# A change to a kernel

A Trainium2 kernel in Tile for eight cores. Each change is traced through the code before it is run; then its result is given, and at the end why.

## The inputs

From the reference program:

~~~python
kernel_name = 'mk_sandwich_d2_jaxref_r4_734202'
~~~

The reference program's inputs, by name, type and shape, before any split over the cores:

~~~text
L0_attn_x: bfloat16 [4, 1024, 256]
L0_attn_Wq: bfloat16 [256, 256]
L0_attn_Wk: bfloat16 [256, 256]
L0_attn_Wv: bfloat16 [256, 256]
L0_ffn_theta: bfloat16 [256, 256]
L0_ffn_phi: bfloat16 [256, 256]
L0_ffn_theta_noise: bfloat16 [256, 256]
L0_ffn_phi_noise: bfloat16 [256, 256]
L1_attn_w_qkv: bfloat16 [3, 16, 16, 256]
L1_attn_w_o: bfloat16 [256, 256]
L1_ffn_w1_w: bfloat16 [1024, 256]
L1_ffn_w1_s: bfloat16 [1024]
L1_ffn_w2_w: bfloat16 [1024, 256]
L1_ffn_w2_s: bfloat16 [1024]
L1_ffn_h1_w: bfloat16 [1024, 1024]
L1_ffn_h1_s: bfloat16 [1024]
L1_ffn_h2_w: bfloat16 [1024, 1024]
L1_ffn_h2_s: bfloat16 [1024]
L1_ffn_w3_w: bfloat16 [256, 1024]
L1_ffn_w3_s: bfloat16 [256]
~~~

## The kernel

This version passes the check below. Lines that stand in the diff are not repeated here, as marked.

~~~python
import math
import ml_dtypes
import numpy as np
# ... lines 4 to 10 stand in the diff
ALU = mybir.AluOpType
AX = mybir.AxisListType
GROUPS = [list(range(8))]
EPS = 1e-5
ALL8 = ("core_a", "core_b", "hbm")
def input_shard_spec():
    return {
        "L0_attn_x": (("core_a", "core_b"), None, None),
        "L1_ffn_w1_w": (ALL8, None),
        "L1_ffn_w2_w": (ALL8, None),
        "L1_ffn_h1_w": (ALL8, None),
        "L1_ffn_h2_w": (ALL8, None),
# ... lines 23 to 29 stand in the diff
        own = i[None, :] <= i[:, None]
        oth = (i[None, :] <= i[:, None]) if j == 1 else (i[None, :] < i[:, None])
        t[j, :, 128:256] = np.where(own, 0.0, -1e30)
        t[j, :, 256:384] = np.where(oth, 0.0, -1e30)
        q = np.arange(64)
# ... lines 35 to 48 stand in the diff
    V, S, P, G, D = nc.vector, nc.scalar, nc.tensor, nc.gpsimd, nc.sync
    with (
        tc.sbuf_pool(name="cst", bufs=1) as cst,
        tc.sbuf_pool(name="wk", bufs=2) as wk,
        tc.psum_pool(name="ps", bufs=1) as ps,
    ):
        def psA(shape, dt=F32, name="pa"):
# ... lines 56 to 86 stand in the diff
        D.dma_start(out=w12_n[:, 1], in_=ins["L1_ffn_w2_w"][:])
        h_n = cst.tile([128, 2, 1024], BF, name="h_n")
        D.dma_start(out=h_n[:, 0], in_=ins["L1_ffn_h1_w"][:])
        D.dma_start(out=h_n[:, 1], in_=ins["L1_ffn_h2_w"][:])
        w3_n = load("w3_n", ins["L1_ffn_w3_w"].rearrange("(b p) i -> p b i", p=128), [128, 2, 128], D)
        scal = cst.tile([128, 4, 8], F32, name="scal")
        for n, k in enumerate(["w1_s", "w2_s", "h1_s", "h2_s"]):
# ... lines 94 to 178 stand in the diff
            for db in range(2):
                P.matmul(out=pA[:], lhsT=wqkT[:, 0, db, 128 * ib:128 * (ib + 1)], rhs=wqkT[:, 1, db], start=db == 0, stop=db == 1)
            S.mul(out=A[:, ib], in_=pA[:], mul=1.0 / 16)
        GT = cst.tile([128, 2, 512], BF, name="GT")
        for jb in range(2):
# ... lines 184 to 215 stand in the diff
            for s in range(2):
                for k in range(2):
                    P.matmul(out=sp[:, s, 0:nk], lhsT=GT[:, k, 128 * t:128 * (t + 1)], rhs=xnT[:, k, s, 0:nk], start=k == 0, stop=k == 1)
                    if k == 0:
                        P.matmul(out=sp[:, s, nk - 128:nk], lhsT=ident, rhs=mbias[s], start=False, stop=False, skip_group_check=True)
            nm = wk.tile([128, 1], F32, name="nm")
            V.tensor_reduce(out=nm[:], in_=sp[:, :, 0:nk], axis=AX.XY, op=ALU.max, negate=True)
            pr = wk.tile([128, 2, 512], BF, name="pr")
            sm = wk.tile([128, 1], F32, name="sm")
            S.activation(out=pr[:, :, 0:nk], in_=sp[:, :, 0:nk], func=ACT.Exp, bias=nm[:], accum_out=sm[:])
            prT = wk.tile([128, 2, 4, 128], BF, name="prT")
            for s in range(2):
                transpose_group([pr[:, s, 128 * w:128 * (w + 1)] for w in range(t + 1)], prT[:, s, 0:t + 1], V if s else S)
            U = wk.tile([128, 2, 128], BF, name="U")
            pu = psA([128, 2, 128], name="pu")
            for db in range(2):
                for s in range(2):
# ... lines 233 to 336 stand in the diff
            for k in range(2):
                P.matmul(out=p1[:], lhsT=wall[:, r, k], rhs=x3T[:, k], start=k == 0, stop=k == 1)
            for k in range(2):
                P.matmul(out=p2[:], lhsT=wall[:, r, 2 + k], rhs=x3T[:, k], start=k == 0, stop=k == 1)
            a = wk.tile([128, 512], F32, name="silu", tag="f2k", bufs=4)
            S.activation(out=a[:], in_=p1[:], func=ACT.Silu, scale=scal[:, 0, r:r + 1])
            V.scalar_tensor_tensor(out=hs[0][:, r], in0=p2[:], scalar=scal[:, 1, r:r + 1], in1=a[:], op0=ALU.mult, op1=ALU.mult)
        for n in range(2):
            for r in range(8):
# ... lines 346 to 372 stand in the diff
~~~

## The check

Each version is built for the chip and then run in the instruction-level simulator with its race detector on. The run must end, and the outputs must be finite and agree with the reference within bounds. A version can fail by a data race, a semaphore race, a deadlock, NaN or inf, wrong values, a read of memory that it has not written, or a refusal by the build. The simulator fills memory that was never written with NaN and refuses most reads of bytes that still belong to an earlier tile. Tile gives a tile its slot at its first write; tiles of one tag take their slots in the order in which the code first writes them, while other ready work may be reordered; a deadlock over slots is found when the kernel is built.

## Change 1, to the kernel above

~~~diff
--- before.py
+++ after.py
@@ -4,7 +4,6 @@
 import concourse.bass as bass
 import concourse.tile as tile
 from concourse import mybir
-from concourse.libnrt import PhysicalAddress, get_dma_mask_from_physical, logical_to_physical_core_id
 BF = mybir.dt.bfloat16
 F32 = mybir.dt.float32
 ACT = mybir.ActivationFunctionType
@@ -23,7 +22,7 @@
         "L1_ffn_w3_w": (None, ALL8),
     }
 def const_table():
-    t = np.zeros((2, 128, 128 * 3 + 64), np.float32)
+    t = np.zeros((2, 128, 128 * 3 + 64 + 8), np.float32)
     i = np.arange(128)
     for j in range(2):
         t[j, :, 0:128] = np.eye(128)
@@ -35,14 +34,8 @@
         k = np.arange(64)
         t[j, 0:64, 384:448] = k[:, None] <= q[None, :]
         t[j, 64:128, 384:448] = (k[:, None] <= q[None, :]) if j == 1 else (k[:, None] < q[None, :])
+        t[j, :, 448:456] = i[:, None] // 16 == np.arange(8)[None, :]
     return t.astype(ml_dtypes.bfloat16)
-def send_plan(arm, to_rank):
-    me = arm.logical
-    rank = me % 8
-    dst = logical_to_physical_core_id(me - rank + to_rank(rank), arm.node_id_4, trn_type="TRN2")
-    src = int(arm) % 128
-    pa = PhysicalAddress.from_phys(dst)
-    return rank, pa.pnc, pa.rid, get_dma_mask_from_physical(src, dst)
 def kernel(tc, ins, outs):
     nc = tc.nc
     out = outs[0]
@@ -56,31 +49,38 @@
             return ps.tile(shape, dt, name=name, tag="pa", bufs=4)
         def psS(shape, dt=F32, name="pS"):
             return ps.tile(shape, dt, name=name, tag="pS", bufs=2)
-        jd = D.partition_id() % 2
+        def copy(eng, out, in_):
+            (eng.copy if eng is S else eng.tensor_copy)(out=out, in_=in_)
+        pid_d = D.partition_id()
+        jd = pid_d % 2
+        pid_v = V.partition_id()
         ctab = nc.inline_tensor(const_table(), name="ctab")
         x_src = ins["L0_attn_x"][0].rearrange("(w p two) d -> two p w d", p=128, two=2)
         xb = cst.tile([128, 2, 4, 256], BF, name="xb")
         D.dma_start(out=xb[:, 0], in_=x_src[bass.ds(jd, 1)].rearrange("o p w d -> (o p) w d"))
         D.dma_start(out=xb[:, 1], in_=x_src[bass.ds(1 - jd, 1)].rearrange("o p w d -> (o p) w d"))
-        C = cst.tile([128, 448], BF, name="C")
+        C = cst.tile([128, 456], BF, name="C")
         D.dma_start(out=C[:], in_=ctab[bass.ds(jd, 1)].rearrange("o p c -> (o p) c"))
         ident = C[:, 0:128]
         mbias = [C[:, 128:256], C[:, 256:384]]
         mask01 = C[:, 384:448]
+        hmask = C[:, 448:456]
         def load(nm, src, shape, eng, dt=BF):
             t = cst.tile(shape, dt, name=nm)
             eng.dma_start(out=t[:], in_=src)
             return t
-        wqk_n = cst.tile([128, 2, 2, 256], BF, name="wqk_n")
+        e0 = cst.tile([128, 4096], BF, name="e0", tag="hs1")
+        e1 = cst.tile([128, 4096], BF, name="e1", tag="hs0")
+        wqk_n = e1[:, 0:1024].rearrange("p (n b d) -> p n b d", n=2, b=2)
         S.dma_start(out=wqk_n[:, 0], in_=ins["L0_attn_Wq"].rearrange("(b p) d -> p b d", p=128))
         S.dma_start(out=wqk_n[:, 1], in_=ins["L0_attn_Wk"].rearrange("(b p) d -> p b d", p=128))
-        wv = load("wv", ins["L0_attn_Wv"].rearrange("(b p) d -> p b d", p=128), [128, 2, 256], S)
-        ang = cst.tile([128, 2, 2, 512], BF, name="ang")
-        G.dma_start(out=ang[:, 0, 0], in_=ins["L0_ffn_theta"].rearrange("(b p) d -> p b d", p=128))
-        G.dma_start(out=ang[:, 0, 1], in_=ins["L0_ffn_theta_noise"].rearrange("(b p) d -> p b d", p=128))
-        G.dma_start(out=ang[:, 1, 0], in_=ins["L0_ffn_phi"].rearrange("(b p) d -> p b d", p=128))
-        G.dma_start(out=ang[:, 1, 1], in_=ins["L0_ffn_phi_noise"].rearrange("(b p) d -> p b d", p=128))
-        wqkv_n = load("wqkv_n", ins["L1_attn_w_qkv"].rearrange("q h k m -> (q h k) m").rearrange("(b p) m -> p b m", p=128), [128, 6, 256], D)
+        ang = [cst.tile([128, 2, 512], BF, name=f"ang{n}") for n in range(2)]
+        for n, (a, b) in enumerate([("theta", "theta_noise"), ("phi", "phi_noise")]):
+            (G if n == 0 else S).dma_start(out=ang[n][:, 0], in_=ins["L0_ffn_" + a].rearrange("(b p) d -> p b d", p=128))
+            (G if n == 0 else S).dma_start(out=ang[n][:, 1], in_=ins["L0_ffn_" + b].rearrange("(b p) d -> p b d", p=128))
+        wv_n = load("wv_n", ins["L0_attn_Wv"].rearrange("(b p) d -> p b d", p=128), [128, 2, 256], S)
+        wqkv_n = e1[:, 2048:3584].rearrange("p (b m) -> p b m", b=6)
+        D.dma_start(out=wqkv_n, in_=ins["L1_attn_w_qkv"].rearrange("q h k m -> (q h k) m").rearrange("(b p) m -> p b m", p=128))
         wo_n = load("wo_n", ins["L1_attn_w_o"].rearrange("(b p) d -> p b d", p=128), [128, 2, 256], D)
         w12_n = cst.tile([128, 2, 256], BF, name="w12_n")
         D.dma_start(out=w12_n[:, 0], in_=ins["L1_ffn_w1_w"][:])
@@ -94,85 +94,67 @@
             G.dma_start(out=scal[:, n], in_=ins["L1_ffn_" + k].rearrange("(b p) -> p b", p=128))
         s3 = cst.tile([128, 2], F32, name="s3")
         G.dma_start(out=s3[:], in_=ins["L1_ffn_w3_s"].rearrange("(b p) -> p b", p=128))
-        gat = cst.tile([128, 8, 4, 256], BF, name="gat")
-        G.memset(gat[:], 0.0)
-        vpad = cst.tile([128, 8, 16, 32], BF, name="vpad")
-        G.memset(vpad[:], 0.0)
-        ones = cst.tile([128, 2, 32], BF, name="ones")
-        G.memset(ones[:], 0.0)
-        G.memset(ones[:, 0, 0:16], 1.0)
-        G.memset(ones[:, 1, 16:32], 1.0)
-        S.preload_act_table_set("trig_and_small")
+        epsb = cst.tile([128, 1], F32, name="epsb")
+        V.memset(epsb[:], EPS)
         csT = cst.tile([128, 2, 512], BF, name="csT")
         MAGIC = 12582912.0
+        S.preload_act_table_set("silu_and_others")
         for n in range(2):
+            E = G if n == 0 else V
             a = wk.tile([128, 512], F32, name="ang_a", tag="f2k", bufs=4)
-            G.tensor_tensor(out=a[:], in0=ang[:, n, 0], in1=ang[:, n, 1], op=ALU.add)
+            u = wk.tile([128, 512], F32, name="ang_u", tag="f2k", bufs=4)
+            E.tensor_tensor(out=a[:], in0=ang[n][:, 0], in1=ang[n][:, 1], op=ALU.add)
+            E.tensor_scalar(out=a[:], in0=a[:], scalar1=1.0 / (2 * math.pi), scalar2=0.25 if n == 0 else 0.0, op0=ALU.mult, op1=ALU.add)
+            E.tensor_scalar(out=u[:], in0=a[:], scalar1=MAGIC, scalar2=-MAGIC, op0=ALU.add, op1=ALU.add)
+            E.tensor_tensor(out=a[:], in0=a[:], in1=u[:], op=ALU.subtract)
             if n == 0:
-                G.tensor_scalar(out=a[:], in0=a[:], scalar1=math.pi / 2, scalar2=None, op0=ALU.add)
-            u = wk.tile([128, 512], F32, name="ang_u", tag="f2k", bufs=4)
-            G.tensor_scalar(out=u[:], in0=a[:], scalar1=1.0 / (2 * math.pi), scalar2=MAGIC, op0=ALU.mult, op1=ALU.add)
-            G.tensor_scalar(out=u[:], in0=u[:], scalar1=-MAGIC, scalar2=-2 * math.pi, op0=ALU.add, op1=ALU.mult)
-            G.tensor_tensor(out=a[:], in0=a[:], in1=u[:], op=ALU.add)
-            G.tensor_scalar(out=a[:], in0=a[:], scalar1=-3.1415925, scalar2=3.1415925, op0=ALU.max, op1=ALU.min)
-            S.activation(out=u[:], in_=a[:], func=ACT.Sin)
-            G.tensor_scalar(out=csT[:, :, 256 * n:256 * (n + 1)], in0=u[:].rearrange("p (b o) -> p b o", b=2),
-                            scalar1=-1.0 if n == 0 else 0.0, scalar2=None, op0=ALU.add)
-        S.preload_act_table_set("natural_log_exp_and_others")
-        epsb = cst.tile([128, 1], F32, name="epsb")
-        V.memset(epsb[:], EPS)
-        def rstd_of(mv, n, name, eps=True):
-            r = wk.tile([128, n], F32, name="rstd_" + name, tag="rstd", bufs=6)
-            S.activation(out=r[:], in_=mv, func=ACT.Ln, bias=epsb[:] if eps else 0.0)
+                S.activation(out=u[:], in_=a[:], func=ACT.Sin, scale=6.283185)
+                G.tensor_scalar(out=csT[:, :, 0:256], in0=u[:].rearrange("p (b o) -> p b o", b=2), scalar1=-1.0, scalar2=None, op0=ALU.add)
+            else:
+                S.activation(out=csT[:, :, 256:512], in_=a[:].rearrange("p (b o) -> p b o", b=2), func=ACT.Sin, scale=6.283185)
+        def mean_var(src, mv):
+            st = wk.tile([128, 6], F32, name="st", tag="st", bufs=6)
+            V.bn_stats(out=st[:], in_=src)
+            V.bn_aggr(out=mv, in_=st[:])
+        def rstd_of(var, n, eps=True):
+            r = wk.tile([128, n], F32, name="rstd", tag="rstd", bufs=6)
+            S.activation(out=r[:], in_=var, func=ACT.Ln, bias=epsb[:] if eps else 0.0)
             S.activation(out=r[:], in_=r[:], func=ACT.Exp, scale=-0.5)
             return r
-        def stats(src, name):
-            st = wk.tile([128, 6], F32, name="st_" + name, tag="st", bufs=6)
-            V.bn_stats(out=st[:], in_=src)
-            return st
-        def ln_tile(src, dst, name):
-            st = stats(src, name)
-            mv = wk.tile([128, 2], F32, name="mv_" + name, tag="mv", bufs=6)
-            V.bn_aggr(out=mv[:], in_=st[:])
-            r = rstd_of(mv[:, 1:2], 1, name)
-            V.tensor_scalar(out=dst, in0=src, scalar1=mv[:, 0:1], scalar2=r[:], op0=ALU.subtract, op1=ALU.mult)
-        def post_ln(src, res, dst, name, var_extra=None):
-            st = stats(src, name)
-            mv = wk.tile([128, 2], F32, name="mv_" + name, tag="mv", bufs=6)
-            V.bn_aggr(out=mv[:], in_=st[:])
-            if var_extra is not None:
-                ve = wk.tile([128, 1], F32, name="ve_" + name, tag="ve", bufs=6)
-                V.tensor_tensor(out=ve[:], in0=mv[:, 1:2], in1=var_extra, op=ALU.add)
-                r = rstd_of(ve[:], 1, name, eps=False)
-            else:
-                r = rstd_of(mv[:, 1:2], 1, name)
-            t = wk.tile([128, 256], F32, name="t_" + name, tag="t_post", bufs=3)
-            V.tensor_scalar(out=t[:], in0=src, scalar1=mv[:, 0:1], scalar2=r[:], op0=ALU.subtract, op1=ALU.mult)
-            V.tensor_tensor(out=dst, in0=t[:], in1=res, op=ALU.add)
-        def transpose_group(blocks, dst, eng, scale=None):
-            n = len(blocks)
-            pt = psA([128, n, 128], BF, name="wtp")
+        def rstd_newton(var, n, nm):
+            v = cst.tile([128, n], F32, name="nv" + nm)
+            y = cst.tile([128, n], F32, name="ny" + nm)
+            t = cst.tile([128, n], F32, name="nt" + nm)
+            V.tensor_scalar(out=v[:], in0=var, scalar1=EPS, scalar2=None, op0=ALU.add)
+            V.tensor_scalar(out=t[:].bitcast(mybir.dt.int32), in0=v[:].bitcast(mybir.dt.int32), scalar1=1, scalar2=None, op0=ALU.arith_shift_right)
+            V.tensor_scalar(out=y[:].bitcast(mybir.dt.int32), in0=t[:].bitcast(mybir.dt.int32), scalar1=-1, scalar2=0x5F3759DF, op0=ALU.mult, op1=ALU.add)
+            for _ in range(3):
+                V.tensor_tensor(out=t[:], in0=y[:], in1=y[:], op=ALU.mult)
+                V.tensor_tensor(out=t[:], in0=t[:], in1=v[:], op=ALU.mult)
+                V.tensor_scalar(out=t[:], in0=t[:], scalar1=-0.5, scalar2=1.5, op0=ALU.mult, op1=ALU.add)
+                V.tensor_tensor(out=y[:], in0=y[:], in1=t[:], op=ALU.mult)
+            return y
+        def transpose_group(blocks, dst, eng):
+            pt = psA([128, len(blocks), 128], BF, name="wtp")
             for i, b in enumerate(blocks):
                 P.transpose(out=pt[:, i], in_=b, identity=ident)
-            if scale is not None:
-                eng.tensor_scalar(out=dst, in0=pt[:], scalar1=scale, scalar2=None, op0=ALU.mult)
-            elif eng is S:
-                S.copy(out=dst, in_=pt[:])
-            else:
-                eng.tensor_copy(out=dst, in_=pt[:])
-        xn = cst.tile([128, 2, 4, 256], BF, name="xn")
-        xnT = cst.tile([128, 2, 2, 512], BF, name="xnT")
+            copy(eng, dst, pt[:])
+        xn = e0[:, 0:2048].rearrange("p (s w d) -> p s w d", s=2, w=4)
+        xnT = e0[:, 2048:4096].rearrange("p (k s q) -> p k s q", k=2, s=2)
         for s in range(2):
+            mv0 = cst.tile([128, 4, 2], F32, name=f"mv0{s}")
             for w in range(4):
-                ln_tile(xb[:, s, w], xn[:, s, w], "l0")
-        for s in range(2):
+                mean_var(xb[:, s, w], mv0[:, w])
+            r0 = rstd_newton(mv0[:, :, 1], 4, str(s))
+            for w in range(4):
+                V.tensor_scalar(out=xn[:, s, w], in0=xb[:, s, w], scalar1=mv0[:, w, 0:1], scalar2=r0[:, w:w + 1], op0=ALU.subtract, op1=ALU.mult)
             for k in range(2):
                 transpose_group([xn[:, s, w, 128 * k:128 * (k + 1)] for w in range(4)],
-                                xnT[:, k, s].rearrange("p (w q) -> p w q", w=4), V if k else S)
-        wqkT = cst.tile([128, 2, 2, 256], BF, name="wqkT")
+                                xnT[:, k, s].rearrange("p (w q) -> p w q", w=4), S)
+        wqkT = e1[:, 1024:2048].rearrange("p (n b d) -> p n b d", n=2, b=2)
         for n in range(2):
             transpose_group([wqk_n[:, n, ib, 128 * db:128 * (db + 1)] for db in range(2) for ib in range(2)],
-                            wqkT[:, n].rearrange("p a (b q) -> p (a b) q", b=2), V)
+                            wqkT[:, n].rearrange("p a (b q) -> p (a b) q", b=2), S)
         A = cst.tile([128, 2, 256], BF, name="A")
         for ib in range(2):
             pA = psA([128, 256])
@@ -184,32 +166,33 @@
             pG = psA([128, 512])
             for ib in range(2):
                 P.matmul(out=pG[:], lhsT=A[:, ib, 128 * jb:128 * (jb + 1)], rhs=xnT[:, ib, 0], start=ib == 0, stop=ib == 1)
-            V.tensor_copy(out=GT[:, jb], in_=pG[:])
-        wqkvT = cst.tile([128, 2, 768], BF, name="wqkvT")
-        wqT = cst.tile([128, 2, 2, 256], BF, name="wqT")
-        woT = cst.tile([128, 2, 256], BF, name="woT")
-        send = cst.tile([128, 22, 128], BF, name="send")
-        wall = cst.tile([128, 8, 22, 128], BF, name="wall")
-        for k in range(2):
-            transpose_group([wqkv_n[:, b, 128 * k:128 * (k + 1)] for b in range(6)],
-                            wqkvT[:, k].rearrange("p (b q) -> p b q", b=6), V)
-            transpose_group([wo_n[:, b, 128 * k:128 * (k + 1)] for b in range(2)],
-                            woT[:, k].rearrange("p (b q) -> p b q", b=2), S)
-        G.memset(wqT[:], 0.0)
-        for v in range(2):
-            G.tensor_scalar(
-                out=wqT[:, :, v].rearrange("p m (h two k) -> p m h two k", two=2, k=16)[:, :, :, v],
-                in0=wqkvT[:, :, 0:256].rearrange("p m (h two k) -> p m h two k", two=2, k=16)[:, :, :, v],
-                scalar1=0.25, scalar2=None, op0=ALU.mult)
-        w3_s = cst.tile([128, 2, 128], BF, name="w3_s")
-        for b in range(2):
-            G.tensor_scalar(out=w3_s[:, b], in0=w3_n[:, b], scalar1=s3[:, b:b + 1], scalar2=None, op0=ALU.mult)
-        transpose_group([w12_n[:, n, 128 * k:128 * (k + 1)] for n in range(2) for k in range(2)] + [w3_s[:, b] for b in range(2)][:0],
-                        send[:, 0:4], S)
-        transpose_group([h_n[:, 0, 128 * k:128 * (k + 1)] for k in range(8)], send[:, 4:12], V)
-        transpose_group([h_n[:, 1, 128 * k:128 * (k + 1)] for k in range(8)], send[:, 12:20], S)
-        transpose_group([w3_s[:, b] for b in range(2)], send[:, 20:22], V)
-        x1 = cst.tile([128, 4, 256], F32, name="x1")
+            copy(S if jb else V, GT[:, jb], pG[:])
+        def centre(dst, src, eng, nm):
+            for b in range(2):
+                mv = cst.tile([128, 2], F32, name=f"cm_{nm}{b}")
+                mean_var(src[b], mv[:])
+                eng.tensor_scalar(out=dst[b], in0=src[b], scalar1=mv[:, 0:1], scalar2=None, op0=ALU.subtract)
+        wv = cst.tile([128, 2, 256], BF, name="wv")
+        centre([wv[:, b] for b in range(2)], [wv_n[:, b] for b in range(2)], G, "wv")
+        def post_ln(src, res, dst, var_extra=None):
+            mv = wk.tile([128, 2], F32, name="mv", tag="mv", bufs=6)
+            mean_var(src, mv[:])
+            if var_extra is not None:
+                V.tensor_tensor(out=mv[:, 1:2], in0=mv[:, 1:2], in1=var_extra, op=ALU.add)
+            r = rstd_of(mv[:, 1:2], 1, eps=var_extra is None)
+            V.scalar_tensor_tensor(out=dst, in0=src, scalar=r[:], in1=res, op0=ALU.mult, op1=ALU.add)
+        def pre_norm_T(x, dst, eng, nm):
+            mv = wk.tile([128, 2], F32, name="mvp", tag="mv", bufs=6)
+            mean_var(x, mv[:])
+            r = rstd_of(mv[:, 1:2], 1)
+            xnb = wk.tile([128, 256], BF, name="xnb", tag="xnb", bufs=3)
+            V.tensor_scalar(out=xnb[:], in0=x, scalar1=mv[:, 0:1], scalar2=r[:], op0=ALU.subtract, op1=ALU.mult)
+            transpose_group([xnb[:, 128 * k:128 * (k + 1)] for k in range(2)], dst, eng)
+        x2 = [cst.tile([128, 256], F32, name=f"x2_{t}") for t in range(4)]
+        x2kv = [cst.tile([128, 2, 2, 2, 64], BF, name=f"x2kv{t}") for t in range(4)]
+        xs = [cst.tile([128, 2, 128], BF, name=f"xs{t}") for t in range(4)]
+        xall = [cst.tile([128, 8, 256], BF, name=f"xall{t}") for t in range(4)]
+        loaded6 = False
         for t in range(4):
             nk = 128 * (t + 1)
             sp = psS([128, 2, 512])
@@ -233,104 +216,130 @@
                     for w in range(t + 1):
                         P.matmul(out=pu[:, db], lhsT=xn[:, s, w, 128 * db:128 * (db + 1)], rhs=prT[:, s, w],
                                  start=(s == 0 and w == 0), stop=(s == 1 and w == t))
-            V.tensor_copy(out=U[:], in_=pu[:])
+            copy(S, U[:], pu[:])
             py = psA([128, 256], name="py")
             for db in range(2):
                 P.matmul(out=py[:], lhsT=U[:, db], rhs=wv[:, db], start=db == 0, stop=db == 1)
             se = wk.tile([128, 1], F32, name="se")
             V.tensor_scalar(out=se[:], in0=sm[:], scalar1=sm[:], scalar2=EPS, op0=ALU.mult, op1=ALU.mult)
-            post_ln(py[:], xb[:, 0, t], x1[:, t], "a0", var_extra=se[:])
-        def pre_norm_T(xs, dstT, name):
-            xnb = wk.tile([128, 4, 256], BF, name="xnb_" + name, tag="xnb", bufs=1)
-            for t in range(4):
-                ln_tile(xs[:, t], xnb[:, t], name)
-                transpose_group([xnb[:, t, 128 * k:128 * (k + 1)] for k in range(2)],
-                                dstT[:, :, 128 * t:128 * (t + 1)], V if t % 2 else S)
-        x1T = cst.tile([128, 2, 512], BF, name="x1T")
-        pre_norm_T(x1, x1T, "f0")
-        x2 = cst.tile([128, 4, 256], F32, name="x2")
-        for t in range(4):
+            x1 = wk.tile([128, 256], F32, name="x1", bufs=3)
+            post_ln(py[:], xb[:, 0, t], x1[:], var_extra=se[:])
+            x1T = wk.tile([128, 2, 128], BF, name="x1T", bufs=2)
+            pre_norm_T(x1[:], x1T[:], S, "f0")
             pf = psA([128, 512], name="pf")
             for k in range(2):
-                P.matmul(out=pf[:], lhsT=x1T[:, k, 128 * t:128 * (t + 1)], rhs=csT[:, k], start=k == 0, stop=k == 1)
+                P.matmul(out=pf[:], lhsT=x1T[:, k], rhs=csT[:, k], start=k == 0, stop=k == 1)
             sq = wk.tile([128, 512], F32, name="sq", tag="f2k", bufs=4)
             S.activation(out=sq[:], in_=pf[:], func=ACT.Square)
             z = wk.tile([128, 256], F32, name="z")
-            V.tensor_tensor(out=z[:], in0=sq[:, 0:256], in1=sq[:, 256:512], op=ALU.add)
-            V.tensor_scalar(out=z[:], in0=z[:], scalar1=2.0 ** -60, scalar2=None, op0=ALU.max)
+            V.scalar_tensor_tensor(out=z[:], in0=sq[:, 0:256], scalar=2.0 ** -60, in1=sq[:, 256:512], op0=ALU.max, op1=ALU.add)
             S.activation(out=z[:], in_=z[:], func=ACT.Ln)
             S.activation(out=z[:], in_=z[:], func=ACT.Exp, scale=0.5)
-            post_ln(z[:], x1[:, t], x2[:, t], "f0p")
-        x2T = cst.tile([128, 2, 2, 512], BF, name="x2T")
-        pre_norm_T(x2, x2T[:, 0], "a1")
-        with tc.collective(replica_groups=GROUPS, shared_outs=[x2T[:, 1]], sems=1, stream="xc") as cc:
-            for arm in tc.SwitchCoreId([mybir.EngineType.Pool], n=256):
-                rank, pnc, rid, mask = send_plan(arm, lambda r: r ^ 1)
-                cc.remote_dma(x2T[:, 1], x2T[:, 0], remote_sem=cc.sems[0], pid=pnc, routing_id=rid, dma_engine_mask=mask)
-                cc.wait_inc(cc.sems[0], bin(mask).count("1"), acquire=[x2T[:, 1]])
+            mv = wk.tile([128, 2], F32, name="mvz", tag="mv", bufs=6)
+            mean_var(z[:], mv[:])
+            r = rstd_of(mv[:, 1:2], 1)
+            V.tensor_scalar(out=z[:], in0=z[:], scalar1=mv[:, 0:1], scalar2=r[:], op0=ALU.subtract, op1=ALU.mult)
+            V.tensor_tensor(out=x2[t][:], in0=z[:], in1=x1[:], op=ALU.add)
+            pre_norm_T(x2[t][:], xs[t][:], S, "a1")
+            V.tensor_copy(out=x2kv[t][:, :, :, 0], in_=xs[t][:].rearrange("p k (b q) -> p k b q", b=2))
+            with tc.collective(replica_groups=GROUPS, shared_outs=[xall[t][:]], sems=1, stream=f"xc{t}") as cc:
+                inc = cc.remote_dma_broadcast_einops(
+                    xall[t][:], xs[t][:].rearrange("p k q -> p (k q)"), remote_sem=cc.sems[0], repeat="R p f -> S p R f")
+                cc.wait_inc(cc.sems[0], inc, acquire=[xall[t][:]])
+            V.tensor_copy(out=x2kv[t][:, :, :, 1], in_=xall[t][:].rearrange("p (a j) f -> p a j f", j=2)[:, bass.ds(pid_v // 2, 1), bass.ds(1 - pid_v % 2, 1)].rearrange("p a j (k b q) -> p (a j k) b q", k=2, b=2))
+        wqkvT = cst.tile([128, 2, 768], BF, name="wqkvT")
+        woT = cst.tile([128, 2, 256], BF, name="woT")
+        wo_c = cst.tile([128, 2, 256], BF, name="wo_c")
+        send = cst.tile([128, 22, 128], BF, name="send")
+        wall = cst.tile([128, 8, 22, 128], BF, name="wall")
+        for k in range(2):
+            transpose_group([wqkv_n[:, b, 128 * k:128 * (k + 1)] for b in range(6)],
+                            wqkvT[:, k].rearrange("p (b q) -> p b q", b=6), V)
+            transpose_group([wo_n[:, b, 128 * k:128 * (k + 1)] for b in range(2)],
+                            wo_c[:, k].rearrange("p (b q) -> p b q", b=2), V)
+        centre([woT[:, b] for b in range(2)], [wo_c[:, b] for b in range(2)], G, "wo")
+        w3_s = cst.tile([128, 2, 128], BF, name="w3_s")
+        for b in range(2):
+            G.tensor_scalar(out=w3_s[:, b], in0=w3_n[:, b], scalar1=s3[:, b:b + 1], scalar2=None, op0=ALU.mult)
+        transpose_group([w12_n[:, n, 128 * k:128 * (k + 1)] for n in range(2) for k in range(2)], send[:, 0:4], V)
+        transpose_group([h_n[:, 0, 128 * k:128 * (k + 1)] for k in range(8)], send[:, 4:12], V)
+        transpose_group([h_n[:, 1, 128 * k:128 * (k + 1)] for k in range(8)], send[:, 12:20], V)
+        w3_c = cst.tile([128, 2, 128], BF, name="w3_c")
+        transpose_group([w3_s[:, b] for b in range(2)], w3_c[:], V)
+        mv3 = cst.tile([128, 2], F32, name="mv3")
+        mean_var(w3_c[:].rearrange("p b q -> p (b q)"), mv3[:])
+        G.tensor_scalar(out=send[:, 20:22], in0=w3_c[:], scalar1=mv3[:, 0:1], scalar2=None, op0=ALU.subtract)
         with tc.collective(replica_groups=GROUPS, shared_outs=[wall[:]], sems=1, stream="wc") as cc:
             inc = cc.remote_dma_broadcast_einops(
                 wall[:].rearrange("p r b q -> p r (b q)"), send[:].rearrange("p b q -> p (b q)"), remote_sem=cc.sems[0], repeat="R p f -> S p R f")
             cc.wait_inc(cc.sems[0], inc, acquire=[wall[:]])
-        qT = cst.tile([128, 2, 2, 512], BF, name="qT")
-        kT = cst.tile([128, 2, 8, 2, 64], BF, name="kT")
-        for T in range(2):
-            for v in range(2):
-                pq = psA([128, 512], name="pq")
+        hm = cst.tile([128, 8, 128], BF, name="hm")
+        V.tensor_copy(out=hm[:], in_=hmask.unsqueeze(2).to_broadcast([128, 8, 128]))
+        peh = [cst.tile([128, 8, 128], BF, name=f"peh{n}") for n in range(2)]
+        for n in range(2):
+            G.memset(peh[n][:], 0.0)
+        kT = [cst.tile([128, 2, 2, 128], BF, name=f"kT{t}") for t in range(4)]
+        va = [cst.tile([128, 2, 16, 17], BF, name=f"va{t}") for t in range(4)]
+        for t in range(4):
+            G.memset(va[t][:], 1.0)
+        x3 = [cst.tile([128, 256], F32, name=f"x3_{t}") for t in range(4)]
+        x3T = cst.tile([128, 2, 512], BF, name="x3T")
+        hu = 0
+        for t in range(4):
+            pq = psA([128, 2, 128], name="pq")
+            for T in range(2):
                 for k in range(2):
-                    P.matmul(out=pq[:], lhsT=wqT[:, k, v, 128 * T:128 * (T + 1)], rhs=x2T[:, 0, k], start=k == 0, stop=k == 1)
-                V.tensor_copy(out=qT[:, T, v], in_=pq[:])
-            for s in range(2):
-                pk = psA([128, 512], name="pk")
+                    P.matmul(out=pq[:, T], lhsT=wqkvT[:, k, 128 * T:128 * (T + 1)], rhs=xs[t][:, k], start=k == 0, stop=k == 1)
+            qs = wk.tile([128, 2, 128], BF, name="qs")
+            V.tensor_scalar(out=qs[:], in0=pq[:], scalar1=0.25, scalar2=None, op0=ALU.mult)
+            qm = wk.tile([128, 2, 8, 128], BF, name="qm")
+            for T in range(2):
+                V.tensor_tensor(out=qm[:, T], in0=hm[:], in1=qs[:, T].unsqueeze(1).to_broadcast([128, 8, 128]), op=ALU.mult)
+            pk = psA([128, 2, 256], name="pk")
+            for T in range(2):
                 for k in range(2):
-                    P.matmul(out=pk[:], lhsT=wqkvT[:, k, 256 + 128 * T:256 + 128 * (T + 1)], rhs=x2T[:, s, k], start=k == 0, stop=k == 1)
-                S.copy(out=kT[:, T, :, s], in_=pk[:].rearrange("p (b q) -> p b q", b=8))
-        for kb in range(8):
-            pv = psA([128, 256], name="pv")
-            for k in range(2):
-                for s in range(2):
-                    P.matmul(out=pv[64 * s:64 * s + 64], lhsT=x2T[:, s, k, 64 * kb:64 * (kb + 1)], rhs=wqkvT[:, k, 512:768], start=k == 0, stop=k == 1)
-            for v in range(2):
-                V.tensor_copy(
-                    out=vpad[:, kb].rearrange("p (h two) c -> p h two c", two=2)[:, :, v, 16 * v:16 * v + 16],
-                    in_=pv[:].rearrange("p (h two k) -> p h two k", two=2, k=16)[:, :, v])
-        aT = cst.tile([128, 2, 512], BF, name="aT")
-        for T in range(2):
-            acc = psA([128, 512], name="acc")
-            den = psA([128, 512], name="den")
-            for kb in range(8):
-                q0 = 64 * kb
-                for v in range(2):
-                    for rp in range(2):
-                        sp = psS([128, 2, 512], name="sp")
-                        for r2 in range(2):
-                            r = 2 * rp + r2
-                            P.matmul(out=sp[:, r2, q0:512], lhsT=kT[32 * r:32 * r + 32, T, kb].rearrange("p s q -> p (s q)"),
-                                     rhs=qT[32 * r:32 * r + 32, T, v, q0:512], start=True, stop=True)
-                        pe = wk.tile([128, 2, 512], BF, name="pe", bufs=4)
-                        S.activation(out=pe[:, :, q0:512], in_=sp[:, :, q0:512], func=ACT.Exp)
+                    P.matmul(out=pk[:, T], lhsT=wqkvT[:, k, 256 + 128 * T:256 + 128 * (T + 1)],
+                             rhs=x2kv[t][:, k].rearrange("p b s q -> p (b s q)"), start=k == 0, stop=k == 1)
+            copy(V, kT[t][:].rearrange("p T b q -> p T (b q)"), pk[:])
+            pv = psA([128, 2, 256], name="pv")
+            for b in range(2):
+                for k in range(2):
+                    P.matmul(out=pv[:, b], lhsT=x2kv[t][:, k, b].rearrange("p s q -> p (s q)"), rhs=wqkvT[:, k, 512:768], start=k == 0, stop=k == 1)
+            copy(V, va[t][:, :, :, 0:16], pv[:].rearrange("p b (h c) -> p b h c", c=16))
+            acc = psA([128, 16, 17], name="acc")
+            for kb in range(2 * t + 2):
+                for T in range(2):
+                    half = kb == 2 * t + 1
+                    q0 = 64 if half else 0
+                    sp = psS([128, 8, 128], name="sp")
+                    for g in range(2):
+                        P.matmul(out=sp[:, 4 * g:4 * g + 4, q0:128], lhsT=kT[kb // 2][:, T, kb % 2],
+                                 rhs=qm[:, T, 4 * g:4 * g + 4, q0:128], start=True, stop=True)
+                    if half:
+                        pe = peh[hu % 2]
+                        hu += 1
+                    else:
+                        pe = wk.tile([128, 8, 128], BF, name="pe", bufs=4)
+                    S.activation(out=pe[:, :, q0:128], in_=sp[:, :, q0:128], func=ACT.Exp)
+                    if kb >= 2 * t:
                         V.tensor_tensor(out=pe[:, :, q0:q0 + 64], in0=pe[:, :, q0:q0 + 64],
-                                        in1=mask01.unsqueeze(1).to_broadcast([128, 2, 64]), op=ALU.mult)
-                        for r2 in range(2):
-                            r = 2 * rp + r2
-                            h = 2 * (4 * T + r) + v
-                            st = kb == 0 and v == 0
-                            en = kb == 7 and v == 1
-                            P.matmul(out=acc[32 * r:32 * r + 32, q0:512], lhsT=vpad[:, kb, h], rhs=pe[:, r2, q0:512], start=st, stop=en, skip_group_check=True)
-                            P.matmul(out=den[32 * r:32 * r + 32, q0:512], lhsT=ones[:, v], rhs=pe[:, r2, q0:512], start=st, stop=en, skip_group_check=True)
-            rc = wk.tile([128, 512], F32, name="rc", tag="f2k", bufs=4)
-            V.reciprocal(out=rc[:], in_=den[:])
-            V.tensor_tensor(out=aT[:, T], in0=acc[:], in1=rc[:], op=ALU.mult)
-        x3 = cst.tile([128, 4, 256], F32, name="x3")
-        for t in range(4):
+                                        in1=mask01.unsqueeze(1).to_broadcast([128, 8, 64]), op=ALU.mult)
+                    for h in range(8):
+                        P.matmul(out=acc[:, 8 * T + h], lhsT=pe[:, h], rhs=va[kb // 2][:, kb % 2, 8 * T + h],
+                                 start=kb == 0, stop=half, skip_group_check=True)
+            rc = wk.tile([128, 16], F32, name="rc")
+            V.reciprocal(out=rc[:], in_=acc[:, :, 16])
+            at = wk.tile([128, 16, 16], BF, name="at")
+            V.tensor_tensor(out=at[:], in0=acc[:, :, 0:16], in1=rc[:].unsqueeze(2).to_broadcast([128, 16, 16]), op=ALU.mult)
+            aT = wk.tile([128, 2, 128], BF, name="aT")
+            atf = at[:].rearrange("p h c -> p (h c)")
+            transpose_group([atf[:, 128 * k:128 * (k + 1)] for k in range(2)], aT[:], V)
             po = psA([128, 256], name="po")
             for k in range(2):
-                P.matmul(out=po[:], lhsT=aT[:, k, 128 * t:128 * (t + 1)], rhs=woT[:, k], start=k == 0, stop=k == 1)
-            post_ln(po[:], x2[:, t], x3[:, t], "a1p")
-        x3T = cst.tile([128, 2, 512], BF, name="x3T")
-        pre_norm_T(x3, x3T, "f1")
-        S.preload_act_table_set("silu_and_others")
-        hs = [cst.tile([128, 8, 512], BF, name=f"h{n}") for n in range(3)]
+                P.matmul(out=po[:], lhsT=aT[:, k], rhs=woT[:, k], start=k == 0, stop=k == 1)
+            post_ln(po[:], x2[t][:], x3[t][:])
+            pre_norm_T(x3[t][:], x3T[:, :, 128 * t:128 * (t + 1)], V, "f1")
+        hs = [cst.tile([128, 8, 512], BF, name=f"h{n}", tag=f"hs{n % 2}") for n in range(3)]
         for r in range(8):
             p1 = psA([128, 512], name="p1")
             p2 = psA([128, 512], name="p2")
@@ -346,27 +355,18 @@
                 p1 = psA([128, 512], name="ph")
                 for k in range(8):
                     P.matmul(out=p1[:], lhsT=wall[:, r, 4 + 8 * n + k], rhs=hs[n][:, k], start=k == 0, stop=k == 7)
-                S.activation(out=hs[n + 1][:, r], in_=p1[:], func=ACT.Gelu, scale=scal[:, 2 + n, r:r + 1])
-        o = cst.tile([128, 4, 256], BF, name="o")
-        S.preload_act_table_set("natural_log_exp_and_others")
+                last = S.activation(out=hs[n + 1][:, r], in_=p1[:], func=ACT.Gelu, scale=scal[:, 2 + n, r:r + 1])
+        gat = [cst.tile([128, 8, 256], BF, name=f"gat{t}") for t in range(4)]
+        with tc.issue_after(last.ins):
+            S.preload_act_table_set("natural_log_exp_and_others")
         for t in range(4):
             pf = psA([128, 256], name="pf3")
             for k in range(8):
                 P.matmul(out=pf[:], lhsT=hs[2][:, k, 128 * t:128 * (t + 1)], rhs=wall[:, k, 20:22].rearrange("p b q -> p (b q)"), start=k == 0, stop=k == 7)
-            post_ln(pf[:], x3[:, t], o[:, t], "f1p")
-        with tc.collective(replica_groups=GROUPS, shared_outs=[gat[:]], sems=1, stream="gc") as cc:
-            for arm in tc.SwitchCoreId([mybir.EngineType.Pool], n=256):
-                rank, pnc, rid, mask = send_plan(arm, lambda r: 0)
-                cc.remote_dma(gat[:, rank], o[:], remote_sem=cc.sems[0], pid=pnc, routing_id=rid, dma_engine_mask=mask)
-                if rank == 0:
-                    tot = 0
-                    me = arm.logical
-                    for r in range(8):
-                        src = logical_to_physical_core_id(me + r, arm.node_id_4, trn_type="TRN2")
-                        tot += bin(get_dma_mask_from_physical(src, int(arm) % 128)).count("1")
-                    cc.wait_inc(cc.sems[0], tot, acquire=[gat[:]])
-        for b in range(4):
-            dst = out[b].rearrange("(w p two) d -> two p w d", p=128, two=2)
-            for j in range(2):
-                eng = D if j == 0 else S
-                eng.dma_start(out=dst[j], in_=gat[:, 2 * b + j])
+            o = wk.tile([128, 256], BF, name="o", bufs=4)
+            post_ln(pf[:], x3[t][:], o[:])
+            with tc.collective(replica_groups=GROUPS, shared_outs=[gat[t][:]], sems=1, stream=f"gc{t}") as cc:
+                inc = cc.remote_dma_broadcast_einops(gat[t][:], o[:], remote_sem=cc.sems[0], repeat="R p f -> S p R f")
+                cc.wait_inc(cc.sems[0], inc, acquire=[gat[t][:]])
+            dst = out.rearrange("b (w p two) d -> w p b two d", p=128, two=2)[t]
+            (D if t % 2 == 0 else S).dma_start(out=dst.rearrange("p b two d -> p (b two) d") if False else dst, in_=gat[t][:].rearrange("p (b two) d -> p b two d", two=2))
~~~

### Trace

1. Hunks in order.
 - The imports lose the libnrt helpers and `send_plan`; `const_table` gains 8 columns (448 to 456).
 - The prologue adds `copy`, `pid_v` and `hmask`. `e0`/`e1` ([128,4096] BF, tags hs1/hs0) hold `xn`/`xnT` and `wqk_n`/`wqkT`/`wqkv_n`. `ang` is split in two.
 - `vpad`, `ones` and the single `gat` with its memset go. The angle arithmetic is in turns, and the first norm uses Newton steps.
 - `wv`, `wo` and `w3` are centred, and `post_ln` no longer subtracts the mean.
 - The first attention and first FFN are fused per t. The exchange becomes four broadcasts `xc{t}` into `xall[t]`, and the weight preparation moves after them.
 - The second attention uses a head-masked `qm`, `kT[t]`, `va[t]` with a ones column, two `peh` tiles, and `acc` [128,16,17] in tag pa.
 - The tail has `hs` in tags hs0/hs1 and four gathers `gc{t}`.

2. Do the shared slots in `cst` (bufs=1) cycle? Tag hs0 holds `e1`, `h0`, `h2`; tag hs1 holds `e0`, `h1`. Each tile is 8192 B. `e1` is last read by the `wqkv_n` transposes, and `e0` by the first attention; both come before `hs[0][:, r]` and `hs[1]` are written. `h2` waits for the reads of `h0` that make `h1`, and those do not need `h2`. The slot chain has no cycle.

3. Do the views in `e1` overlap? `wqk_n` takes 0:1024, `wqkT` 1024:2048, `wqkv_n` 2048:3584. In `e0`, `xn` takes 0:2048 and `xnT` 2048:4096. All are disjoint, and each range is written before it is read.

4. PSUM capacity: pa has four one-bank slots. pS has two slots of 4096 B, two banks each. That is 8 banks. `sp` [128,8,128] F32 is 4096 B, and `sp[:, 4 * g:4 * g + 4, q0:128]` spans at most 512 fp32, one bank for each g. `pk` and `pv` are 2048 B, and `acc` is 16·17·4 = 1088 B. Each matmul stays in one bank. `acc` holds one pa slot through the kb loop, where only pS tiles are otherwise taken, so three pa slots remain.

5. Angles: `a` minus its rounded value lies in [-0.5, 0.5], and `scale=6.283185` gives at most 3.1415925 in magnitude. The 0.25 turn for n == 0 makes the cosine. Newton: `y` starts from an integer formula rounded in fp32, since VectorE computes in fp32 and is exact only below 2^24. The rounding touches low bits of a seed that three iterations refine, so values stay close.

6. Centring: `wv` columns are the 256 outputs, and so are those of `wo_c[:, k]` and `w3_c`, so each product has row mean near zero. Dropping the subtraction in `post_ln` agrees. GpSimd's centring operands are all SBUF tiles, so its lack of PSUM access is not touched.

7. Exchange: the partner slice is rank 2·(pid//2) + 1 - pid%2, which for pid 0 is 1 and for pid 5 is 4. `cc.wait_inc(cc.sems[0], inc, acquire=[xall[t][:]])` precedes the copy into `x2kv[t][:, :, :, 1]`; slot 0 is written from `xs[t]`. Both halves exist before `kT` is formed. The broadcast helper's body is not printed.

8. Second attention, scores: `hmask` selects partitions 16h..16h+15, so `qm[:, T, h]` keeps one head, and a 128-row contraction with `kT[kb // 2][:, T, kb % 2]` gives that head's scores. For the half block q0 = 64: `peh` columns 0:64 stay zero from `G.memset(peh[n][:], 0.0)`, and only 64:128 are rewritten. No unwritten byte is read.

9. Second attention, accumulation. The lines are `P.matmul(out=acc[:, 8 * T + h], lhsT=pe[:, h], rhs=va[kb // 2][:, kb % 2, 8 * T + h],` and `start=kb == 0, stop=half, skip_group_check=True)`. All 16 heads write 17-column pieces of one bank, on all 128 partitions. Can their groups be open together with a start each? The Trainium skill's PSUM page says a first-of-group matmul clears the written bits of the whole 2 KiB bank across the quadrants it writes, leaving the data, and a later matmul without it overwrites where the bit is clear.

 Take t = 0, kb = 0. Head 0 starts: columns 0:17 are written, bits set. Head 1 starts: the bank's bits are cleared, then 17:34 set. This repeats to head 15. At the end only columns 255:272 have bits set; the data of heads 0..14 is intact but unmarked.

 Now kb = 1, start False. Head 0 finds clear bits and overwrites, so kb = 0's sum is lost. The same holds for heads 1..14. Head 15 alone adds.

10. What values result for t = 0? kb = 1 equals 2·0+1, so `half` is true and `pe` is a `peh` tile with zero query columns 0:64. For heads 0..14 and queries 0..63, the overwriting product is 0 in all 17 columns, the denominator column included. Then `V.reciprocal(out=rc[:], in_=acc[:, :, 16])` takes 1/0, which is inf, and the following multiply is 0·inf = NaN in `at`. It passes through `aT`, `po`, `post_ln` and `x3[0]` to the output.

 Does another line mark those bits? No VectorE write sets them, and no other matmul targets `acc`; `skip_group_check=True` only silences a check.

11. A middle tile, t = 1: kb = 0 leaves bits for head 15 only; kb = 1 (full, q0 = 0) overwrites and sets bits for the others; kb = 2, 3 add. Only block 0 is lost, giving finite wrong values. At t = 3, kb = 2..7 likewise add and block 0 is lost. Tile 0 is where the denominator becomes zero.

12. Contrast with the removed form: `acc[32 * r:32 * r + 32, q0:512]` put each r in its own quadrant, so its starts did not clear one another. `pq`, `pk`, `pv` and `pu` in the new code finish one group before the next starts, so clearing bits of a finished group costs nothing there.

13. Tail: `gat[t]` is acquired before the output DMA, and `o` has four buffers for four t. Nothing there precedes the finding.

14. Weighing: the cleared bits follow from program order on TensorE, so the loss occurs on every schedule. Tile t = 0 meets it first, as a zero denominator and then inf and NaN; the finite errors at t ≥ 1 come later. The forecast is a failure by NaN or inf.

Verdict before the run: it produces NaN or inf (chance of passing: 10 in 100).

### Result

The version produced NaN or inf.

~~~text
concourse.bass_interp.WorkerFailure: Worker process crashed during simulation: 1 (exit code 1), 2 (exit code 1), 3 (exit code 1), 4 (exit code 1), 5 (exit code 1)
Worker 1 raised bass_rust.NonfiniteError: rc_903 has 15360 nonfinite elements, 46.875%
(The other workers' errors are in this exception's `raised`, and on stderr.)
~~~

## Trying a fix

Steps 9 and 10 found this fault. In `rc_903`, 46.875% is 15/16 of the heads times 64/128 of the queries; 15360 of 32768 counts `rc` broadcast to [128, 16, 16]. Repair must keep every head's kb = 0 sum: zero `acc` and drop all its starts, independent of matmul order.

~~~diff
--- before.py
+++ after.py
@@ -308,4 +308,5 @@
             copy(V, va[t][:, :, :, 0:16], pv[:].rearrange("p b (h c) -> p b h c", c=16))
             acc = psA([128, 16, 17], name="acc")
+            V.memset(acc[:], 0.0)
             for kb in range(2 * t + 2):
                 for T in range(2):
@@ -327,5 +328,5 @@
                     for h in range(8):
                         P.matmul(out=acc[:, 8 * T + h], lhsT=pe[:, h], rhs=va[kb // 2][:, kb % 2, 8 * T + h],
-                                 start=kb == 0, stop=half, skip_group_check=True)
+                                 start=False, stop=half, skip_group_check=True)
             rc = wk.tile([128, 16], F32, name="rc")
             V.reciprocal(out=rc[:], in_=acc[:, :, 16])
~~~

With `acc` zeroed, a head's first product gives the same sum whether its written bit is stale or clear, and no start clears another head's bits. The ones column then keeps block 0's denominator. No tile is added; the memset only takes the pa slot earlier, in the same order. What remains is a fault hidden behind the NaN, in the exchange, the centring or the four gathers. Chance of passing: 82 in 100.

The patched version passed the check.

The run confirms that the zeroed `acc` without starts gives correct values, and that no second fault that this check reports hid behind the first; it does not test the other repair, a start on only the first matmul issued into the bank, and the patched version was not run on a chip. The patch cures the fault and keeps the whole change. The first matmul into `acc` now waits for a VectorE write. No other printed place needs mending.

## Why change 1 failed

The rule is on the Trainium skill's PSUM page: a group's start clears written bits by bank and quadrant, not by the columns it writes. Before the change, `acc` and `den` were separate tiles, each `r` had its own quadrant, and the start was limited to `kb == 0 and v == 0`. On a chip the same clearing loses the sums, so the run is harmed: the page reports it as measured on trn2.

The trace in hindsight. The forecast was right. Step 9 decided it, by walking the 16 starts through one bank; step 10 added the zero `peh` columns that turn a lost sum into a zero denominator. The message gives a count that fits step 10's set; it does not say which heads.

Steps 9 and 10 hold. The simulator stopped at `rc`, so step 10's onward path through `at` to the output was not run, nor were step 11's finite errors. Step 7 left the broadcast helper's body unseen; the patched version uses the same lines, which closes that doubt for the check. The trace named no second fault.

To carry over. When a change packs several accumulation groups into disjoint columns of one PSUM bank on the same 32-partition quadrants and interleaves them over a loop, list each start in issue order and check that only the first matmul issued in that bank and quadrant has it, or that the groups' region is zeroed first and none has it.
